# A change to a kernel

A Trainium2 kernel in raw Bass. Each change is traced through the code before it is run; then its result is given, and at the end why.

## The inputs

From the reference program:

~~~python
kernel_name = 'mk_dlrm_tower_d1_rec_r8_bdb8f2'
~~~

The reference program's inputs, by name, type and shape:

~~~text
dense_ctx: float32 [1024, 16]
ids: int32 [1024, 24]
tbl_0: float32 [125000, 16]
tbl_1: float32 [1000, 16]
tbl_2: float32 [1000, 16]
tbl_3: float32 [1000, 16]
tbl_4: float32 [1250, 16]
tbl_5: float32 [12500, 16]
tbl_6: float32 [1250, 16]
tbl_7: float32 [12500, 16]
tbl_8: float32 [125000, 16]
tbl_9: float32 [1250, 16]
tbl_10: float32 [1000, 16]
tbl_11: float32 [12500, 16]
tbl_12: float32 [12500, 16]
tbl_13: float32 [1000, 16]
tbl_14: float32 [12500, 16]
tbl_15: float32 [1250, 16]
tbl_16: float32 [1000, 16]
tbl_17: float32 [1250, 16]
tbl_18: float32 [125000, 16]
tbl_19: float32 [12500, 16]
tbl_20: float32 [125000, 16]
tbl_21: float32 [1250, 16]
tbl_22: float32 [12500, 16]
tbl_23: float32 [1000, 16]
W_top1: float32 [208, 512]
b_top1: float32 [512]
W_top2: float32 [512, 256]
b_top2: float32 [256]
W_top3: float32 [256, 1]
L0_rec_W0: float32 [576, 64]
L0_rec_W1: float32 [1536, 64]
L0_rec_W2: float32 [1536, 64]
~~~

## The kernel

This version passes the check below. Lines that stand in the diff are not repeated here, as marked.

~~~python
from contextlib import ExitStack
import numpy as np
import concourse.bass as bass
from concourse import mybir
F32 = mybir.dt.float32
F32R = mybir.dt.float32r
I32 = mybir.dt.int32
ALU = mybir.AluOpType
ACT = mybir.ActivationFunctionType
P = 128
BATCH, FEATURES, DIM, HIDDEN = 1024, 24, 16, 64
TILES = BATCH // P
CHUNK = 512
PAIR = 2 * CHUNK
# ... lines 15 to 27 stand in the diff
def dlrm_cin_tower(nc, ids, tables, w0, w0_mirror, w1, w2, top1, top1_bias, top2, top2_bias, top3,
                   dense_t, identity, select_h, same_sample, out):
    with ExitStack() as ctx:
        def sb(name, shape, dtype=F32):
            return ctx.enter_context(nc.sbuf_tensor(name, shape, dtype))
        def ps(name, shape):
            return ctx.enter_context(nc.psum_tensor(name, shape, F32))
        def sem(name):
            return ctx.enter_context(nc.semaphore(name))
        x0_rows = nc.dram_tensor("x0_rows", [TILES, (FEATURES + FB) * DIM, P], F32, kind="Internal").ap()
        x0_groups = nc.dram_tensor("x0_groups", [TILES, P, DIM, FEATURES], F32, kind="Internal").ap()
        x0_f = x0_rows.rearrange("s (f d) b -> s f (d b)", d=DIM)
        ids_all = sb("ids_all", [P, TILES, FEATURES], I32)
        ids_tile = sb("ids_tile", [P, FEATURES], I32)
        embedded = sb("embedded", [P, FEATURES * DIM])
        x0_t = sb("x0_t", [P, NI, P])
        x0_by_f = sb("x0_by_f", [P, 2, NI, PAIR])
        x0_by_g = sb("x0_by_g", [P, 2, NI, PAIR])
        x1_split = sb("x1_split", [P, 2, PAIR], F32R)
        products = sb("products", [P, RING, NI, PAIR])
        embedded_df = sb("embedded_df", [P, DIM, FEATURES])
# ... lines 49 to 87 stand in the diff
        x0_stored = sem("x0_stored")
        by_f_loaded = [sem("by_f_loaded_0"), sem("by_f_loaded_1")]
        by_g_loaded = [sem("by_g_loaded_0"), sem("by_g_loaded_1")]
        x0_grouped = sem("x0_grouped")
        w0_ready = sem("w0_ready")
        select_ready = sem("select_ready")
        squares_made = sem("squares_made")
        x1_made = sem("x1_made")
        x1_high = sem("x1_high")
        x1_low = sem("x1_low")
        x1_spread = sem("x1_spread")
# ... lines 99 to 159 stand in the diff
                nc.gpsimd.tensor_copy(ids_tile[:], ids_all[:, s, :]).then_inc(ids_ready, 1)
                pool.wait_ge(ids_ready, s + 1)
                pool.sem_inc(pool_passed, 1)
            def gather(features):
                for f in features:
# ... lines 165 to 171 stand in the diff
                pool.wait_ge(x1_high, 4 * s + 2 * c + 2)
                pool.wait_ge(x1_low, 4 * s + 2 * c + 2)
                done = 7 * s + 3 * c
                if not (isinstance(s, int) and s + c == 0):
                    pool.wait_ge(z1_step, done)
# ... lines 177 to 204 stand in the diff
                sum_d(s - 1, 1)
                gather(range(half, FEATURES))
                sum_d(s, 0)
            sum_d(TILES - 2, 1)
            sum_d(TILES - 1, 0)
            sum_d(TILES - 1, 1)
# ... lines 211 to 218 stand in the diff
                pe.wait_ge(squares_made, 2 * s + c + 1)
                for i in range(NI):
                    for u in range(2):
                        mm = nc.tensor.matmul(x1_ps[u * HIDDEN:(u + 1) * HIDDEN, :], w0_sb[:, i, :],
                                              x0_by_g[:, c, i, u * CHUNK:(u + 1) * CHUNK],
                                              start=(i == 0), stop=(i == NI - 1))
                mm.then_inc(x1_made, 1)
            def spread_x1(s, c, j):
                n = 8 * s + 4 * c + j
                if not (isinstance(s, int) and n < 2):
                    pe.wait_ge(products_made, n - 1)
                if j == 0:
                    pe.wait_ge(x1_high, 4 * s + 2 * c + 2)
                    pe.wait_ge(x1_low, 4 * s + 2 * c + 2)
                for u in range(2):
                    cols = slice(u * CHUNK, (u + 1) * CHUNK)
                    mm = nc.tensor.matmul(x1_by_h[:, j % 2, cols], select[:, j, :], x1_split[:, c, cols],
                                          start=True, stop=True)
                mm.then_inc(x1_spread, 1)
            def layer2(s, c, j):
                pe.wait_ge(products_made, 8 * s + 4 * c + j + 1)
                if j == 0 and not (isinstance(s, int) and 2 * s + c == 0):
                    pe.wait_ge(x2_copied, 4 * s + 2 * c)
                for i in range(NI):
                    for u in range(2):
                        mm = nc.tensor.matmul(x2_ps[u * HIDDEN:(u + 1) * HIDDEN, :], w1_sb[:, j, i, :],
# ... lines 245 to 255 stand in the diff
                columns = x2[:].rearrange("r (g b) d -> r g (b d)", b=GROUP)
# ... lines 257 to 371 stand in the diff
                dve.wait_ge(by_f_loaded[c], 48 * s + 48)
                dve.wait_ge(by_g_loaded[c], 48 * s + 48)
                nc.vector.tensor_tensor(x0_by_g[:, c], x0_by_f[:, c], x0_by_g[:, c],
                                        ALU.mult).then_inc(squares_made, 1)
            def product(s, c, j):
                n = 8 * s + 4 * c + j
                dve.wait_ge(x1_spread, n + 1)
                if not (isinstance(s, int) and n < RING):
                    dve.wait_ge(products_used, n + 1 - RING)
                spread = x1_by_h[:, j % 2, :].unsqueeze(1).broadcast_to([P, NI, PAIR])
                nc.vector.tensor_tensor(products[:, j % RING], x0_by_f[:, c], spread,
                                        ALU.mult).then_inc(products_made, 1)
            def low_part(s, c):
                dve.wait_ge(x1_high, 4 * s + 2 * c + 2)
                for u in range(2):
                    here, there = slice(u * HIDDEN, (u + 1) * HIDDEN), slice((1 - u) * HIDDEN, (2 - u) * HIDDEN)
# ... lines 388 to 395 stand in the diff
                product(s, c, 2)
# ... lines 397 to 424 stand in the diff
                act.wait_ge(x1_made, 2 * s + c + 1)
                if not (isinstance(s, int) and s == 0):
                    act.wait_ge(z1_step, 7 * s - 4 + 4 * c)
                    act.wait_ge(x1_spread, 8 * s - 4 + 4 * c)
                for u in range(2):
                    rows, cols = slice(u * HIDDEN, (u + 1) * HIDDEN), slice(u * CHUNK, (u + 1) * CHUNK)
                    nc.scalar.activation(x1_split[rows, c, cols], x1_ps[rows, :],
                                         ACT.Copy).then_inc(x1_high, 1)
# ... lines 433 to 535 stand in the diff
    for j in range(NJ):
        for h in range(HB):
            select_h[:, HB * j + h, j, h, :] = 1.0
    same_sample = np.repeat(np.eye(GROUP, dtype=np.float32), DIM, axis=0)
    return identity, select_h.reshape(P, NJ, P), same_sample
def kernel(**inputs):
    import concourse.bacc as bacc
    from concourse.bass_utils import run_bass_kernel_spmd
    x = {k: np.asarray(v) for k, v in inputs.items()}
    identity, select_h, same_sample = constants()
    w0 = x["L0_rec_W0"].reshape(FEATURES, FEATURES, HIDDEN)
    w0_rows = np.stack([np.roll(w0, -FB * i, axis=1)[FB * i:FB * i + FB, 0:HB] for i in range(NI)])
    w0_back = np.stack([np.roll(w0, -FB * i, axis=0)[0:HB, FB * i:FB * i + FB] for i in range(NI)])
    w0_back[:, 0:FB] = 0.0
    arrays = {
        "ids": x["ids"].reshape(TILES, P, FEATURES),
        "w0": w0_rows.transpose(2, 1, 0, 3).reshape(P, NI, HIDDEN),
        "w0_mirror": w0_back.transpose(1, 2, 0, 3).reshape(P, NI, HIDDEN),
        "w1": x["L0_rec_W1"].reshape(NI, FB, NJ, HB, HIDDEN).transpose(3, 1, 2, 0, 4).reshape(P, NJ, NI, HIDDEN),
        "w2": x["L0_rec_W2"].reshape(2, HALF_F, HIDDEN, HIDDEN).transpose(0, 2, 1, 3).reshape(P, HALF_F, HIDDEN),
        "top1": x["W_top1"], "top1_bias": x["b_top1"].reshape(M1, P).T,
        "top2": x["W_top2"], "top2_bias": x["b_top2"].reshape(M2, P).T,
        "top3": x["W_top3"].reshape(M2, P).T, "dense_t": x["dense_ctx"].T,
        "identity": identity, "select_h": select_h, "same_sample": same_sample,
    }
    names = [f"tbl_{f}" for f in range(FEATURES)]
    arrays.update({n: x[n] for n in names})
    arrays = {f"in_{k}": np.ascontiguousarray(v) for k, v in arrays.items()}
    nc = bacc.Bacc("TRN2", target_bir_lowering=False, num_devices=1)
    aps = {k[3:]: nc.dram_tensor(k, v.shape, mybir.dt.from_np(v.dtype), kind="ExternalInput").ap()
           for k, v in arrays.items()}
    out = nc.dram_tensor("out_y", (BATCH, 1), F32, kind="ExternalOutput").ap()
    dlrm_cin_tower(nc, aps["ids"], [aps[n] for n in names], aps["w0"], aps["w0_mirror"], aps["w1"],
                   aps["w2"], aps["top1"], aps["top1_bias"], aps["top2"], aps["top2_bias"], aps["top3"],
                   aps["dense_t"], aps["identity"], aps["select_h"], aps["same_sample"], out)
    result = run_bass_kernel_spmd(nc, [arrays], core_ids=[0])
    return result.results[0]["out_y"]
~~~

## The check

Each version is built for the chip and then run in the instruction-level simulator with its race detector on. The run must end, and the outputs must be finite and agree with the reference within bounds. A version can fail by a data race, a semaphore race, a deadlock, NaN or inf, wrong values, a read of memory that it has not written, or a refusal by the build. The simulator fills memory that was never written with NaN and refuses most reads of bytes that still belong to an earlier tile. The race detector takes semaphore waits and drains, with what follows from them, as order. Queue order serves between TensorE's matmuls and transposes, except in the row-tile case below; on another engine it does not order a compute instruction's write after an earlier compute instruction's read, whatever the distance. It also counts as data races, when nothing orders them, two engines on one PSUM bank and 32-partition quadrant, reads included; two matmuls from different row tiles of one tiling mode into one bank and quadrant; and two Pool instructions in which different Q7 cores both read or both write the same 16 partitions, the cores being counted from each operand's start partition. A wait on an engine's compute instruction covers its earlier compute instructions. Most reads of SBUF or PSUM bytes last written under another tensor's name are refused, padding included.

## Change 1, to the kernel above

~~~diff
--- before.py
+++ after.py
@@ -15,13 +15,14 @@
 COLUMNS = DIM * P
 FB, HB = 8, 16
 NI, NJ = FEATURES // FB, HIDDEN // HB
-RING = 2
+RING = 4
 GROUP = P // DIM
 GROUPS = P // GROUP
 BATCHES = 4
 PER_BATCH = GROUPS // BATCHES
 HALF_F = FEATURES // 2
-SLOTS = HALF_F + 1
+BLOCK = (HALF_F + 1) * GROUP
+HALF = TILES // 2
 TOP1, TOP2 = 512, 256
 N_DENSE = 16
 M1, M2 = TOP1 // P, TOP2 // P
@@ -49,39 +50,38 @@
         x2 = sb("x2", [HIDDEN, P, DIM])
         grouped_x2 = sb("grouped_x2", [P, GROUPS, HIDDEN])
         grouped_x0 = sb("grouped_x0", [P, GROUPS, FEATURES])
-        block_x0 = sb("block_x0", [P, GROUPS, 2, SLOTS, GROUP])
-        inter = sb("inter", [P, SLOTS, BATCH])
+        block_x0 = sb("block_x0", [P, GROUPS, 1 + FEATURES, GROUP])
+        inter = sb("inter", [P, HALF_F, CHUNK])
+        z23 = sb("z23", [P, BATCH])
         z1_a = sb("z1_a", [P, CHUNK])
-        z1_b = sb("z1_b", [P, 2 * P])
-        z1_c = sb("z1_c", [P, P])
         z1 = sb("z1", [P, BATCH])
+        z1_dense = sb("z1_dense", [HIDDEN + N_DENSE, BATCH])
+        upper = sb("upper", [HIDDEN, CHUNK])
         w0_sb = sb("w0_sb", [P, NI, HIDDEN])
-        w0_mirror_sb = sb("w0_mirror_sb", [P, NI, HIDDEN])
         w1_sb = sb("w1_sb", [P, NJ, NI, HIDDEN])
         w2_sb = sb("w2_sb", [P, HALF_F, HIDDEN])
-        top1_z1 = sb("top1_z1", [P, TOP1])
+        top1_z1_dense = sb("top1_z1_dense", [HIDDEN + N_DENSE, TOP1])
         top1_z23 = sb("top1_z23", [P, TOP1])
-        top1_dense = sb("top1_dense", [N_DENSE, TOP1])
         top2_sb = sb("top2_sb", [P, M1, TOP2])
         top3_sb = sb("top3_sb", [P, M2])
         bias1 = sb("bias1", [P, M1])
         bias2 = sb("bias2", [P, M2])
-        dense_sb = sb("dense_sb", [N_DENSE, BATCH])
         ident = sb("ident", [P, P])
-        select_f32 = sb("select_f32", [P, NJ, P])
         select = sb("select", [P, NJ, P], F32R)
         sample_mask = sb("sample_mask", [P, GROUP])
-        y_row = sb("y_row", [1, BATCH])
+        hidden1 = sb("hidden1", [P, M1, CHUNK])
+        hidden2 = sb("hidden2", [P, M2, CHUNK])
         x1_by_h = ps("x1_by_h", [P, 2, PAIR])
         x1_ps = ps("x1_ps", [P, CHUNK])
         x2_ps = ps("x2_ps", [P, CHUNK])
         group_ps = ps("group_ps", [P, 2, CHUNK])
-        spare = x0_by_f[:].rearrange("p a b c -> p (a b c)")
-        hidden1 = spare[:, 0:M1 * BATCH].rearrange("p (m b) -> p m b", m=M1)
-        hidden2 = spare[:, M1 * BATCH:(M1 + M2) * BATCH].rearrange("p (m b) -> p m b", m=M2)
+        select_f32 = hidden1[:, 0, :].rearrange("p (j q) -> p j q", j=NJ)
+        w0_mirror_sb = hidden2[:, 0, 0:NI * HIDDEN].rearrange("p (i o) -> p i o", i=NI)
+        y_row = hidden1[0:1, 0, :]
+        ids_loaded = sem("ids_loaded")
         loaded = sem("loaded")
-        gathered = sem("gathered")
         ids_ready = sem("ids_ready")
+        gathered = [sem(f"gathered_{i}") for i in range(NI)]
         x0_transposed = sem("x0_transposed")
         x0_t_copied = sem("x0_t_copied")
         x0_permuted = sem("x0_permuted")
@@ -99,61 +99,88 @@
         products_made = sem("products_made")
         products_used = sem("products_used")
         x2_copied = sem("x2_copied")
-        group_made = sem("group_made")
-        group_copied = sem("group_copied")
         block_ready = sem("block_ready")
         z1_step = sem("z1_step")
-        z3_made = sem("z3_made")
-        z3_copied = sem("z3_copied")
-        mlp_made = sem("mlp_made")
-        mlp_copied = sem("mlp_copied")
+        step_made = sem("step_made")
+        step_copied = sem("step_copied")
+        z1_moved, z1_added = sem("z1_moved"), sem("z1_added")
+        z3_moved, z3_added = sem("z3_moved"), sem("z3_added")
         stored = sem("stored")
         pe_passed, pool_passed = sem("pe_passed"), sem("pool_passed")
-        N_LOADS = 16
-        LOADED = 16 * 17
+        USUAL = (("T0", "T1"), ("T2", "T3"), ("I0",), ("I1",), ("I2",), ("I3",))
+        PLANS = {5: (("T0", "T1"), ("T2", "T3", "Z"), ("I0",), ("I1", "A0"), ("A1", "I2"), ("A2", "I3")),
+                 6: (("T0", "T1", "A3"), ("T2", "T3"), ("B0", "I0"), ("I1",), ("B1", "I2"), ("I3", "Y")),
+                 7: (("T0", "T1"), ("T2", "T3"), ("I0",), ("I1", "I2"), ("I3",), ()),
+                 8: (("T0", "T1", "T2", "T3", "I0", "I1", "I2", "I3",
+                      "Z", "A0", "A1", "A2", "A3", "B0", "B1", "Y"),)}
+        STEP = {}
+        for t in sorted(PLANS):
+            for name in (name for place in PLANS[t] for name in place):
+                STEP[t, name] = 2 * BATCHES * (min(PLANS) - 1) + len(STEP)
+        def step_number(t, name):
+            if (isinstance(t, int) and t in PLANS):
+                return STEP[t, name]
+            return 2 * BATCHES * (t - 1) + int(name[1]) + (BATCHES if name[0] == "I" else 0)
+        def step_bank(t, name):
+            number = step_number(t, name) if isinstance(t, int) else int(name[1])
+            return group_ps[:, number % 2, :]
+        def steps_at(t, place):
+            if isinstance(t, int) and t in PLANS:
+                return PLANS[t][place]
+            return () if isinstance(t, int) and t == 0 else USUAL[place]
+        LOADED = 16 * 15
         block = ctx.enter_context(nc.Block())
         @block.sync
         def _(sp):
+            sp.dma_start(ids_all[:], ids.rearrange("s p f -> p s f")).then_inc(ids_loaded, 16)
             for dst, src in (
-                (ids_all[:], ids.rearrange("s p f -> p s f")),
-                (ident[:], identity), (w0_sb[:], w0), (w0_mirror_sb[:], w0_mirror),
-                (select_f32[:], select_h), (w1_sb[:], w1), (sample_mask[:], same_sample),
-                (w2_sb[:], w2), (top1_z1[0:HIDDEN, :], top1[0:HIDDEN, :]),
-                (top1_z1[HIDDEN:P, :], top1[0:HIDDEN, :]),
+                (ident[:], identity), (w0_sb[:], w0), (w0_mirror_sb, w0_mirror),
+                (select_f32, select_h), (w1_sb[:], w1), (sample_mask[:], same_sample),
+                (w2_sb[:], w2), (top1_z1_dense[0:HIDDEN, :], top1[0:HIDDEN, :]),
                 (top1_z23[:], top1[HIDDEN:3 * HIDDEN, :]),
-                (top1_dense[:], top1[3 * HIDDEN:3 * HIDDEN + N_DENSE, :]),
+                (top1_z1_dense[HIDDEN:, :], top1[3 * HIDDEN:, :]),
                 (top2_sb[:], top2.rearrange("(k p) n -> p k n", p=P)), (top3_sb[:], top3),
-                (bias1[:], top1_bias), (bias2[:], top2_bias), (dense_sb[:], dense_t),
+                (bias1[:], top1_bias), (bias2[:], top2_bias), (z1_dense[HIDDEN:, :], dense_t),
             ):
                 sp.dma_start(dst, src).then_inc(loaded, 16)
-            def tile(s, first=False):
-                sp.wait_ge(x0_t_copied, s + 1)
-                sp.wait_ge(x0_permuted, s + 1)
+            def load_by_f(s, c, i):
+                sp.dma_start(x0_by_f[:, c, i, :],
+                             x0_f[s, FB * i:FB * i + FB, c * PAIR:(c + 1) * PAIR].unsqueeze(0)
+                             .broadcast_to([HB, FB, PAIR])).then_inc(by_f_loaded[c], 16)
+            def load_by_g(s, c, i):
+                sp.dma_start(x0_by_g[:, c, i, :],
+                             x0_f[s, FB * i:FB * i + HB, c * PAIR:(c + 1) * PAIR].unsqueeze(1)
+                             .broadcast_to([HB, FB, PAIR])).then_inc(by_g_loaded[c], 16)
+            for i in range(NI):
+                sp.wait_ge(x0_t_copied, i + 1)
+                sp.dma_start(x0_rows[0, i * P:(i + 1) * P, :], x0_t[:, i, :]).then_inc(x0_stored, 16)
+                if i == 0:
+                    sp.dma_start(x0_rows[0, FEATURES * DIM:, :], x0_t[:, 0, :]).then_inc(x0_stored, 16)
+                sp.wait_ge(x0_stored, 32 + 16 * i)
+                load_by_f(0, 0, i)
+                if i >= 1:
+                    load_by_g(0, 0, i - 1)
+            load_by_g(0, 0, NI - 1)
+            for i in range(NI):
+                load_by_f(0, 1, i)
+                load_by_g(0, 1, i)
+            sp.wait_ge(x0_permuted, 1)
+            sp.dma_start(x0_groups[0], embedded_df[:]).then_inc(x0_stored, 16)
+            with sp.Fori(1, TILES) as s:
+                sp.wait_ge(x0_t_copied, s + NI)
                 sp.dma_start(x0_rows[s, 0:FEATURES * DIM, :].rearrange("(i p) b -> p i b", p=P),
                              x0_t[:]).then_inc(x0_stored, 16)
                 sp.dma_start(x0_rows[s, FEATURES * DIM:, :], x0_t[:, 0, :]).then_inc(x0_stored, 16)
+                sp.wait_ge(x0_permuted, s + 1)
                 sp.dma_start(x0_groups[s], embedded_df[:]).then_inc(x0_stored, 16)
-                sp.wait_ge(x0_stored, 48 * s + 48)
+                sp.wait_ge(x0_stored, 48 * s + 80)
                 for c in range(2):
-                    cols = slice(c * PAIR, (c + 1) * PAIR)
-                    if not first:
-                        sp.wait_ge(x1_made, 2 * s - 1 + c)
+                    sp.wait_ge(x1_made, 2 * s - 1 + c)
                     for i in range(NI):
-                        sp.dma_start(x0_by_g[:, c, i, :],
-                                     x0_f[s, FB * i:FB * i + HB, cols].unsqueeze(1).broadcast_to([HB, FB, PAIR])
-                                     ).then_inc(by_g_loaded[c], 16)
-                    if not first:
-                        sp.wait_ge(products_made, 8 * s - 4 + 4 * c)
+                        load_by_g(s, c, i)
+                    sp.wait_ge(products_made, 8 * s - 4 + 4 * c)
                     for i in range(NI):
-                        sp.dma_start(x0_by_f[:, c, i, :],
-                                     x0_f[s, FB * i:FB * i + FB, cols].unsqueeze(0).broadcast_to([HB, FB, PAIR])
-                                     ).then_inc(by_f_loaded[c], 16)
-            tile(0, first=True)
-            with sp.Fori(1, TILES) as s:
-                tile(s)
-            sp.wait_ge(mlp_copied, 2 * M1 + 2 * M2 + 2)
-            sp.dma_start(out.rearrange("b o -> o b"), y_row[:]).then_inc(stored, 16)
-            sp.wait_ge(stored, 16)
+                        load_by_f(s, c, i)
         @block.gpsimd
         def _(pool):
             def copy_ids(s):
@@ -165,7 +192,7 @@
                     nc.gpsimd.indirect_dma_start(
                         out=embedded[:, f * DIM:(f + 1) * DIM], out_offset=None, in_=tables[f],
                         in_offset=bass.IndirectOffsetOnAxis(ap=ids_tile[:, f:f + 1], axis=0),
-                    ).then_inc(gathered, 16)
+                    ).then_inc(gathered[f // FB], 16)
             def sum_d(s, c):
                 part = x1_split[:, c, :].bitcast(F32)
                 total = z1[:, bass.ts(s, P)]
@@ -177,28 +204,28 @@
                 nc.gpsimd.tensor_tensor(z1_a[:], part[:, 0:CHUNK], part[:, CHUNK:PAIR],
                                         ALU.add).then_inc(z1_step, 1)
                 pool.wait_ge(z1_step, done + 1)
-                nc.gpsimd.tensor_tensor(z1_b[:], z1_a[:, 0:2 * P], z1_a[:, 2 * P:4 * P],
+                nc.gpsimd.tensor_tensor(z1_a[:, 0:2 * P], z1_a[:, 0:2 * P], z1_a[:, 2 * P:4 * P],
                                         ALU.add).then_inc(z1_step, 1)
                 pool.wait_ge(z1_step, done + 2)
                 if c == 0:
-                    nc.gpsimd.tensor_tensor(total, z1_b[:, 0:P], z1_b[:, P:2 * P],
+                    nc.gpsimd.tensor_tensor(total, z1_a[:, 0:P], z1_a[:, P:2 * P],
                                             ALU.add).then_inc(z1_step, 1)
                 else:
-                    nc.gpsimd.tensor_tensor(z1_c[:], z1_b[:, 0:P], z1_b[:, P:2 * P],
+                    nc.gpsimd.tensor_tensor(z1_a[:, 0:P], z1_a[:, 0:P], z1_a[:, P:2 * P],
                                             ALU.add).then_inc(z1_step, 1)
                     pool.wait_ge(z1_step, done + 3)
-                    nc.gpsimd.tensor_tensor(total, total, z1_c[:], ALU.add).then_inc(z1_step, 1)
+                    nc.gpsimd.tensor_tensor(total, total, z1_a[:, 0:P], ALU.add).then_inc(z1_step, 1)
             half = FEATURES // 2
-            pool.wait_ge(loaded, LOADED)
+            pool.wait_ge(ids_loaded, 16)
             copy_ids(0)
             gather(range(FEATURES))
-            pool.wait_ge(x0_transposed, 1)
+            pool.wait_ge(x0_transposed, NI)
             pool.wait_ge(x0_permuted, 1)
             copy_ids(1)
             gather(range(FEATURES))
             sum_d(0, 0)
             with pool.Fori(1, TILES - 1) as s:
-                pool.wait_ge(x0_transposed, s + 1)
+                pool.wait_ge(x0_transposed, s + NI)
                 pool.wait_ge(x0_permuted, s + 1)
                 copy_ids(s + 1)
                 gather(range(half))
@@ -211,8 +238,8 @@
         @block.tensor
         def _(pe):
             def transpose_x0(s):
-                pe.wait_ge(gathered, 16 * FEATURES * s + 16 * FEATURES)
                 for i in range(NI):
+                    pe.wait_ge(gathered[i], 16 * FB * s + 16 * FB)
                     mm = nc.tensor.transpose(x1_ps[:, i * P:(i + 1) * P], embedded[:, i * P:(i + 1) * P], ident[:])
                 mm.then_inc(x0_transposed, 1)
             def layer1(s, c):
@@ -245,11 +272,7 @@
                                               products[:, j % RING, i, u * CHUNK:(u + 1) * CHUNK],
                                               start=(j == 0 and i == 0), stop=(j == NJ - 1 and i == NI - 1))
                 mm.then_inc(products_used, 1)
-            def group_bank(s, m):
-                pe.wait_ge(group_copied, 8 * s + m + 1)
-                return group_ps[:, m % 2, :]
-            def transpose_groups(s, k):
-                bank = group_bank(s, k)
+            def transpose_groups(bank, s, k):
                 if k == 0:
                     pe.wait_ge(x2_copied, 4 * s + 4)
                 pe.sem_inc(pe_passed, 1)
@@ -257,115 +280,114 @@
                 for n in range(PER_BATCH):
                     mm = nc.tensor.transpose(bank[:, n * HIDDEN:(n + 1) * HIDDEN],
                                              columns[:, k * PER_BATCH + n, :], ident[0:HIDDEN, 0:HIDDEN])
-                mm.then_inc(group_made, 1)
-            def interact_groups(s, k):
-                bank = group_bank(s, BATCHES + k)
+                return mm
+            def interact_groups(bank, s, k):
                 pe.wait_ge(block_ready, 8 * s + 9)
-                width = SLOTS * GROUP
                 for n in range(PER_BATCH):
                     g = k * PER_BATCH + n
-                    for half in range(2):
-                        mm = nc.tensor.matmul(bank[half * HIDDEN:(half + 1) * HIDDEN, n * width:(n + 1) * width],
-                                              grouped_x2[:, g, :],
-                                              block_x0[:, g, half, :, :],
-                                              start=True, stop=True)
-                mm.then_inc(group_made, 1)
-            def tile(s, first=False, last=False):
-                spread_x1(s, 0, 2)
+                    nc.tensor.matmul(bank[0:HIDDEN, n * BLOCK:(n + 1) * BLOCK],
+                                     grouped_x2[:, g, :], block_x0[:, g, 0:1 + HALF_F, :],
+                                     start=True, stop=True)
+                    mm = nc.tensor.matmul(bank[HIDDEN:P, n * BLOCK + GROUP:(n + 1) * BLOCK],
+                                          grouped_x2[:, g, :], block_x0[:, g, 1 + HALF_F:, :],
+                                          start=True, stop=True)
+                return mm
+            def sum_z3(bank, u):
+                pe.wait_ge(step_copied, STEP[5 if u == 0 else 8, "Z"] + (1 if u == 0 else 2))
+                for t in range(HALF_F):
+                    half = t % 2
+                    mm = nc.tensor.matmul(bank[half * HIDDEN:(half + 1) * HIDDEN, :], w2_sb[:, t, :],
+                                          inter[:, t, :], start=(t < 2), stop=(t >= HALF_F - 2))
+                return mm
+            def mlp1(bank, u, m):
+                cols, units = slice(u * CHUNK, (u + 1) * CHUNK), slice(m * P, (m + 1) * P)
+                pe.wait_ge(z1_added, u + 1)
+                nc.tensor.matmul(bank, top1_z1_dense[:, units], z1_dense[:, cols], start=True, stop=False)
+                pe.wait_ge(z3_added, u + 1)
+                return nc.tensor.matmul(bank, top1_z23[:, units], z23[:, cols], start=False, stop=True)
+            def mlp2(bank, t, m):
+                pe.wait_ge(step_copied, STEP[t, "A3"] + 3)
+                for k in range(M1):
+                    mm = nc.tensor.matmul(bank, top2_sb[:, k, m * P:(m + 1) * P], hidden1[:, k, :],
+                                          start=(k == 0), stop=(k == M1 - 1))
+                return mm
+            def mlp3(bank, t):
+                pe.wait_ge(step_copied, STEP[t, "B1"] + 3)
+                for k in range(M2):
+                    mm = nc.tensor.matmul(bank[0:1, :], top3_sb[:, k:k + 1], hidden2[:, k, :],
+                                          start=(k == 0), stop=(k == M2 - 1))
+                return mm
+            def steps(t, place):
+                for name in steps_at(t, place):
+                    number, bank = step_number(t, name), step_bank(t, name)
+                    pe.wait_ge(step_copied, number + 1)
+                    if isinstance(t, int) and (t, "Z") in STEP and number == STEP[t, "Z"] + 2:
+                        pe.wait_ge(z3_added, 1 if t == 5 else 2)
+                    u, m = (1 if isinstance(t, int) and t == 8 else 0), int(name[1:] or 0)
+                    if name[0] == "T":
+                        mm = transpose_groups(bank, t - 1, m)
+                    elif name[0] == "I":
+                        mm = interact_groups(bank, t - 1, m)
+                    elif name == "Z":
+                        mm = sum_z3(bank, u)
+                    elif name[0] == "A":
+                        mm = mlp1(bank, u, m)
+                    elif name[0] == "B":
+                        mm = mlp2(bank, 8 if t == 8 else 6, m)
+                    else:
+                        mm = mlp3(bank, t)
+                    mm.then_inc(step_made, 1)
+            def tile(s, last=False):
+                if not last:
+                    transpose_x0(s + 1)
                 layer2(s, 0, 0)
-                if not last:
-                    transpose_x0(s + 1)
-                if not first:
-                    transpose_groups(s - 1, 0)
-                    transpose_groups(s - 1, 1)
                 spread_x1(s, 0, 3)
+                if not last:
+                    pe.wait_ge(x0_t_copied, s + 1 + NI)
+                layer1(s, 1)
+                steps(s, 0)
                 layer2(s, 0, 1)
-                if not last:
-                    pe.wait_ge(x0_t_copied, s + 2)
-                layer1(s, 1)
-                if not first:
-                    transpose_groups(s - 1, 2)
-                    transpose_groups(s - 1, 3)
+                steps(s, 1)
+                spread_x1(s, 1, 0)
                 layer2(s, 0, 2)
-                spread_x1(s, 1, 0)
                 spread_x1(s, 1, 1)
                 layer2(s, 0, 3)
                 spread_x1(s, 1, 2)
+                steps(s, 2)
                 layer2(s, 1, 0)
-                if not first:
-                    interact_groups(s - 1, 0)
-                    interact_groups(s - 1, 1)
                 spread_x1(s, 1, 3)
+                if not last:
+                    layer1(s + 1, 0)
+                steps(s, 3)
                 layer2(s, 1, 1)
-                if not last:
-                    layer1(s + 1, 0)
+                steps(s, 4)
+                if not last:
+                    spread_x1(s + 1, 0, 0)
                 layer2(s, 1, 2)
-                if not first:
-                    interact_groups(s - 1, 2)
-                if not last:
-                    spread_x1(s + 1, 0, 0)
+                if not last:
                     spread_x1(s + 1, 0, 1)
                 layer2(s, 1, 3)
-                if not first:
-                    interact_groups(s - 1, 3)
+                if not last:
+                    spread_x1(s + 1, 0, 2)
+                steps(s, 5)
             pe.wait_ge(loaded, LOADED)
-            transpose_x0(0)
+            for i, bank in enumerate((x1_ps, x2_ps, group_ps[:, 0, :])):
+                pe.wait_ge(gathered[i], 16 * FB)
+                nc.tensor.transpose(bank[:, 0:P], embedded[:, i * P:(i + 1) * P], ident[:]
+                                    ).then_inc(x0_transposed, 1)
             pe.wait_ge(w0_ready, 1)
             pe.wait_ge(select_ready, 1)
-            pe.wait_ge(x0_t_copied, 1)
+            pe.wait_ge(x0_t_copied, NI)
             layer1(0, 0)
-            spread_x1(0, 0, 0)
-            spread_x1(0, 0, 1)
-            tile(0, first=True)
-            with pe.Fori(1, TILES - 1) as s:
+            for j in range(NJ - 1):
+                spread_x1(0, 0, j)
+            tile(0)
+            with pe.Fori(1, HALF + 1) as s:
                 tile(s)
-            tile(TILES - 1, last=True)
-            for k in range(BATCHES):
-                transpose_groups(TILES - 1, k)
-            for k in range(BATCHES):
-                interact_groups(TILES - 1, k)
-            pe.wait_ge(group_copied, 8 * TILES + 2)
-            for t in range(HALF_F):
-                for u in range(2):
-                    mm = nc.tensor.matmul(x2_ps[u * HIDDEN:(u + 1) * HIDDEN, :], w2_sb[:, t, :],
-                                          inter[:, 1 + t, u * CHUNK:(u + 1) * CHUNK],
-                                          start=(t == 0), stop=(t == HALF_F - 1))
-            mm.then_inc(z3_made, 1)
-            def bank(n):
-                if n >= 4:
-                    pe.wait_ge(mlp_copied, n - 3)
-                return x1_by_h[:, (n // 2) % 2, (n % 2) * CHUNK:(n % 2 + 1) * CHUNK]
-            pe.wait_ge(z1_step, 7 * TILES)
-            pe.wait_ge(z3_copied, 2)
-            n = 0
-            for u in range(2):
-                cols = slice(u * CHUNK, (u + 1) * CHUNK)
-                for m in range(M1):
-                    to, units = bank(n), slice(m * P, (m + 1) * P)
-                    nc.tensor.matmul(to, top1_z1[:, units], z1[:, cols], start=True, stop=False)
-                    nc.tensor.matmul(to, top1_dense[:, units], dense_sb[:, cols], start=False, stop=False)
-                    nc.tensor.matmul(to, top1_z23[:, units], inter[:, 0, cols],
-                                     start=False, stop=True).then_inc(mlp_made, 1)
-                    n += 1
-            for u in range(2):
-                cols = slice(u * CHUNK, (u + 1) * CHUNK)
-                pe.wait_ge(mlp_copied, M1 * (u + 1))
-                for m in range(M2):
-                    to, units = bank(n), slice(m * P, (m + 1) * P)
-                    for k in range(M1):
-                        mm = nc.tensor.matmul(to, top2_sb[:, k, units], hidden1[:, k, cols],
-                                              start=(k == 0), stop=(k == M1 - 1))
-                    mm.then_inc(mlp_made, 1)
-                    n += 1
-            for u in range(2):
-                cols = slice(u * CHUNK, (u + 1) * CHUNK)
-                to = bank(n)
-                pe.wait_ge(mlp_copied, 2 * M1 + M2 * (u + 1))
-                for k in range(M2):
-                    mm = nc.tensor.matmul(to[0:1, :], top3_sb[:, k:k + 1], hidden2[:, k, cols],
-                                          start=(k == 0), stop=(k == M2 - 1))
-                mm.then_inc(mlp_made, 1)
-                n += 1
+            tile(5)
+            tile(6)
+            tile(7, last=True)
+            steps(8, 0)
         @block.vector
         def _(dve):
             def square(s, c):
@@ -388,8 +410,20 @@
                     cols = slice(u * CHUNK, (u + 1) * CHUNK)
                     nc.vector.tensor_tensor(x1_split[there, c, cols], x1_ps[here, :], x1_split[here, c, cols],
                                             ALU.subtract).then_inc(x1_low, 1)
-            def pair(s, c, nxt):
+            def add_z1(u):
+                cols = slice(u * CHUNK, (u + 1) * CHUNK)
+                dve.wait_ge(z1_moved, u + 1)
+                nc.vector.tensor_tensor(z1_dense[0:HIDDEN, cols], z1[0:HIDDEN, cols], upper[:],
+                                        ALU.add).then_inc(z1_added, 1)
+            def add_z3(u):
+                bank = step_bank(8 if u else 5, "Z")
+                dve.wait_ge(z3_moved, u + 1)
+                nc.vector.tensor_tensor(z23[HIDDEN:P, u * CHUNK:(u + 1) * CHUNK], bank[0:HIDDEN, :], upper[:],
+                                        ALU.add).then_inc(z3_added, 1)
+            def pair(s, c, nxt, mlp=False):
                 product(s, c, 0)
+                if mlp:
+                    add_z1(0)
                 product(s, c, 1)
                 if nxt is not None:
                     square(*nxt)
@@ -397,28 +431,36 @@
                 if nxt is not None:
                     low_part(*nxt)
                 product(s, c, 3)
+                if mlp:
+                    add_z3(0)
             dve.wait_ge(loaded, LOADED)
             nc.vector.tensor_tensor(w0_sb[HIDDEN:P], w0_sb[HIDDEN:P], w0_mirror_sb[HIDDEN:P],
                                     ALU.add).then_inc(w0_ready, 1)
-            nc.vector.tensor_copy(select[:], select_f32[:]).then_inc(select_ready, 1)
+            nc.vector.tensor_copy(select[:], select_f32).then_inc(select_ready, 1)
             square(0, 0)
             low_part(0, 0)
             pair(0, 0, (0, 1))
             pair(0, 1, (1, 0))
-            with dve.Fori(1, TILES - 1) as s:
+            with dve.Fori(1, HALF + 1) as s:
                 pair(s, 0, (s, 1))
                 pair(s, 1, (s + 1, 0))
-            pair(TILES - 1, 0, (TILES - 1, 1))
-            pair(TILES - 1, 1, None)
+            pair(5, 0, (5, 1), mlp=True)
+            pair(5, 1, (6, 0))
+            pair(6, 0, (6, 1))
+            pair(6, 1, (7, 0))
+            pair(7, 0, (7, 1))
+            pair(7, 1, None)
+            add_z1(1)
+            add_z3(1)
         @block.scalar
         def _(act):
             def copy_x0(s):
-                act.wait_ge(gathered, 16 * FEATURES * s + 16 * FEATURES)
-                if not (isinstance(s, int) and s == 0):
-                    act.wait_ge(x0_stored, 48 * s)
+                for i in range(NI):
+                    act.wait_ge(gathered[i], 16 * FB * s + 16 * FB)
+                act.wait_ge(x0_stored, 48 * s + 32)
                 nc.scalar.activation(embedded_df[:], embedded[:].rearrange("p (f d) -> p d f", d=DIM),
                                      ACT.Copy).then_inc(x0_permuted, 1)
-                act.wait_ge(x0_transposed, s + 1)
+                act.wait_ge(x0_transposed, s + NI)
                 nc.scalar.activation(x0_t[:], x1_ps[:, 0:NI * P].rearrange("p (i b) -> p i b", i=NI),
                                      ACT.Copy).then_inc(x0_t_copied, 1)
             def high_part(s, c):
@@ -433,103 +475,109 @@
             def copy_x2(s, c):
                 act.wait_ge(products_used, 8 * s + 4 * c + 4)
                 if c == 0 and not (isinstance(s, int) and s == 0):
-                    act.wait_ge(group_made, 8 * s - 4)
+                    act.wait_ge(step_made, step_number(s, "T3") + 1)
                 for u in range(2):
                     d0, dims = 8 * c + 4 * u, CHUNK // P
                     nc.scalar.activation(x2[:, :, d0:d0 + dims].rearrange("r b d -> r d b"),
                                          x2_ps[u * HIDDEN:(u + 1) * HIDDEN, :].rearrange("r (d b) -> r d b", d=dims),
                                          ACT.Copy).then_inc(x2_copied, 1)
-            def copy_grouped(s, k):
-                act.wait_ge(group_made, 8 * s + k + 1)
-                nc.scalar.activation(grouped_x2[:, k * PER_BATCH:(k + 1) * PER_BATCH, :],
-                                     group_ps[:, k % 2, 0:PER_BATCH * HIDDEN].rearrange(
-                                         "p (n r) -> p n r", n=PER_BATCH),
-                                     ACT.Copy).then_inc(group_copied, 1)
-            def block_diagonal(s, samples):
+            def block_diagonal(s):
                 act.wait_ge(x0_grouped, 16 * s + 16)
-                for b in samples:
-                    for half in range(2):
-                        ins = nc.scalar.activation(
-                            block_x0[:, :, half, 1:SLOTS, b],
-                            grouped_x0[:, :, half * HALF_F:(half + 1) * HALF_F],
-                            ACT.Copy, scale=sample_mask[:, b:b + 1])
-                    ins.then_inc(block_ready, 1)
+                for b in range(GROUP):
+                    nc.scalar.activation(block_x0[:, :, 1:, b], grouped_x0[:], ACT.Copy,
+                                         scale=sample_mask[:, b:b + 1]).then_inc(block_ready, 1)
             def load_groups(s, first=False):
-                act.wait_ge(x0_stored, 48 * s + 48)
+                act.wait_ge(x0_stored, 48 * s + 80)
                 if not first:
                     act.wait_ge(block_ready, 8 * s + 1)
                 act.dma_start(grouped_x0[:], x0_groups[s].rearrange("(g b) d f -> (b d) g f", b=GROUP)
                               ).then_inc(x0_grouped, 16)
-            def copy_interactions(s, k):
-                act.wait_ge(group_made, 8 * s + BATCHES + k + 1)
-                samples = inter[:, :, bass.ds(s * P + k * PER_BATCH * GROUP, PER_BATCH * GROUP)]
+            def copy_groups(bank, s, k):
+                return nc.scalar.activation(grouped_x2[:, k * PER_BATCH:(k + 1) * PER_BATCH, :],
+                                            bank[:, 0:PER_BATCH * HIDDEN].rearrange(
+                                                "p (n r) -> p n r", n=PER_BATCH), ACT.Copy)
+            def copy_interactions(bank, s, k):
+                first = k * PER_BATCH * GROUP
+                in_half = s % HALF if isinstance(s, int) else s
+                block = bank[:, 0:PER_BATCH * BLOCK].rearrange("p (n t b) -> p t n b", n=PER_BATCH, b=GROUP)
                 nc.scalar.activation(
-                    samples.rearrange("p t (n b) -> p t n b", n=PER_BATCH),
-                    group_ps[:, k % 2, 0:PER_BATCH * SLOTS * GROUP].rearrange(
-                        "p (n t b) -> p t n b", n=PER_BATCH, t=SLOTS),
-                    ACT.Copy).then_inc(group_copied, 1)
+                    z23[0:HIDDEN, bass.ds(s * P + first, PER_BATCH * GROUP)].rearrange(
+                        "p (n b) -> p n b", n=PER_BATCH), block[0:HIDDEN, 0], ACT.Copy)
+                return nc.scalar.activation(
+                    inter[:, :, bass.ds(in_half * P + first, PER_BATCH * GROUP)].rearrange(
+                        "p t (n b) -> p t n b", n=PER_BATCH), block[:, 1:], ACT.Copy)
+            def move_z1(u):
+                act.wait_ge(z1_step, 7 * HALF * (u + 1))
+                nc.scalar.activation(upper[:], z1[HIDDEN:P, u * CHUNK:(u + 1) * CHUNK],
+                                     ACT.Copy).then_inc(z1_moved, 1)
+            def move_z3(bank, u):
+                act.wait_ge(z1_added, u + 1)
+                act_moved = nc.scalar.activation(upper[:], bank[HIDDEN:P, :], ACT.Copy)
+                act_moved.then_inc(z3_moved, 1)
+                act.wait_ge(z3_moved, u + 1)
+                return act.sem_inc(step_copied, 1)
+            def relu(to, bank, bias, m):
+                return nc.scalar.activation(to[:, m, :], bank, ACT.Relu, bias=bias[:, m:m + 1])
+            def copies(t, place):
+                for name in steps_at(t, place):
+                    number, bank = step_number(t, name), step_bank(t, name)
+                    act.wait_ge(step_made, number + 1)
+                    u, m = (1 if isinstance(t, int) and t == 8 else 0), int(name[1:] or 0)
+                    if name[0] == "T":
+                        copy_groups(bank, t - 1, m).then_inc(step_copied, 1)
+                    elif name[0] == "I":
+                        copy_interactions(bank, t - 1, m).then_inc(step_copied, 1)
+                    elif name == "Z":
+                        move_z3(bank, u)
+                    elif name[0] == "A":
+                        relu(hidden1, bank, bias1, m).then_inc(step_copied, 1)
+                    elif name[0] == "B":
+                        relu(hidden2, bank, bias2, m).then_inc(step_copied, 1)
+                    else:
+                        nc.scalar.activation(y_row, bank[0:1, :], ACT.Copy).then_inc(step_copied, 1)
+                        act.wait_ge(step_copied, number + 3)
+                        act.dma_start(out.rearrange("b o -> o b")[:, u * CHUNK:(u + 1) * CHUNK], y_row
+                                      ).then_inc(stored, 16)
             def tile(s, first=False, last=False):
                 if not last:
                     copy_x0(s + 1)
+                if isinstance(s, int) and s == 5:
+                    move_z1(0)
+                high_part(s, 1)
+                copies(s, 0)
+                copies(s, 1)
                 if not first:
-                    copy_grouped(s - 1, 0)
-                    copy_grouped(s - 1, 1)
-                high_part(s, 1)
-                if not first:
-                    copy_grouped(s - 1, 2)
-                    copy_grouped(s - 1, 3)
-                    block_diagonal(s - 1, range(GROUP // 2))
+                    block_diagonal(s - 1)
                 copy_x2(s, 0)
-                if not first:
-                    block_diagonal(s - 1, range(GROUP // 2, GROUP))
+                copies(s, 2)
                 load_groups(s, first)
-                if not first:
-                    copy_interactions(s - 1, 0)
-                    copy_interactions(s - 1, 1)
                 if not last:
                     high_part(s + 1, 0)
-                if not first:
-                    copy_interactions(s - 1, 2)
+                copies(s, 3)
+                copies(s, 4)
+                if last:
+                    block_diagonal(s)
+                    move_z1(1)
                 copy_x2(s, 1)
-                if not first:
-                    copy_interactions(s - 1, 3)
+                copies(s, 5)
             act.wait_ge(loaded, LOADED)
-            act.sem_inc(group_copied, 2)
-            for half in range(2):
-                ins = nc.scalar.activation(block_x0[:, :, half, 0, :],
-                                           sample_mask[:].unsqueeze(1).broadcast_to([P, GROUPS, GROUP]), ACT.Copy)
-            ins.then_inc(block_ready, 1)
-            copy_x0(0)
+            act.sem_inc(step_copied, 2)
+            nc.scalar.activation(block_x0[:, :, 0, :], sample_mask[:].unsqueeze(1).broadcast_to([P, GROUPS, GROUP]),
+                                 ACT.Copy).then_inc(block_ready, 1)
+            for i, bank in enumerate((x1_ps, x2_ps, group_ps[:, 0, :])):
+                act.wait_ge(x0_transposed, i + 1)
+                nc.scalar.activation(x0_t[:, i, :], bank[:, 0:P], ACT.Copy).then_inc(x0_t_copied, 1)
+            nc.scalar.activation(embedded_df[:], embedded[:].rearrange("p (f d) -> p d f", d=DIM),
+                                 ACT.Copy).then_inc(x0_permuted, 1)
             high_part(0, 0)
             tile(0, first=True)
-            with act.Fori(1, TILES - 1) as s:
+            with act.Fori(1, HALF + 1) as s:
                 tile(s)
-            tile(TILES - 1, last=True)
-            for k in range(BATCHES):
-                copy_grouped(TILES - 1, k)
-            block_diagonal(TILES - 1, range(GROUP))
-            for k in range(BATCHES):
-                copy_interactions(TILES - 1, k)
-            act.wait_ge(z3_made, 1)
-            for u in range(2):
-                nc.scalar.activation(inter[HIDDEN:P, 0, u * CHUNK:(u + 1) * CHUNK],
-                                     x2_ps[u * HIDDEN:(u + 1) * HIDDEN, :], ACT.Copy).then_inc(z3_copied, 1)
-            n = 0
-            act.wait_ge(products_made, 8 * TILES)
-            for hidden, bias, count in ((hidden1, bias1, M1), (hidden2, bias2, M2)):
-                for u in range(2):
-                    for m in range(count):
-                        bank = x1_by_h[:, (n // 2) % 2, (n % 2) * CHUNK:(n % 2 + 1) * CHUNK]
-                        act.wait_ge(mlp_made, n + 1)
-                        nc.scalar.activation(hidden[:, m, u * CHUNK:(u + 1) * CHUNK], bank, ACT.Relu,
-                                             bias=bias[:, m:m + 1]).then_inc(mlp_copied, 1)
-                        n += 1
-            for u in range(2):
-                bank = x1_by_h[:, (n // 2) % 2, (n % 2) * CHUNK:(n % 2 + 1) * CHUNK]
-                act.wait_ge(mlp_made, n + 1)
-                nc.scalar.activation(y_row[:, u * CHUNK:(u + 1) * CHUNK], bank[0:1, :],
-                                     ACT.Copy).then_inc(mlp_copied, 1)
-                n += 1
+            tile(5)
+            tile(6)
+            tile(7, last=True)
+            copies(8, 0)
+            act.wait_ge(stored, 32)
 def constants():
     identity = np.eye(P, dtype=np.float32)
     select_h = np.zeros((2, HIDDEN, NJ, HB, FB), np.float32)
~~~

### Trace

1. The hunks, in order.
 - Constants: RING goes from 2 to 4; SLOTS goes, BLOCK = 104 and HALF = 4 come.
 - Buffers: `block_x0` is [P,16,25,8] and `inter` is [P,12,512]. `z23`, `z1_dense`, `upper`, `hidden1` and `hidden2` are new. `select_f32`, `w0_mirror_sb` and `y_row` become views of `hidden1`/`hidden2`.
 - Semaphores: `gathered` becomes three; `step_made`/`step_copied`, z1/z3 moved and added, and `ids_loaded` are new. PLANS/STEP number the steps.
 - SP: tile 0 is stored and loaded block by block, and the output store leaves this queue.
 - Pool: `z1_a` is summed in place.
 - PE: order changed; Z, A, B, Y steps use `group_ps`.
 - DVE: `add_z1`, `add_z3`.
 - ACT: `copies`, `move_z1`, `move_z3`, output DMA.

2. Does SBUF fit? Bytes per partition:
 - ids 768+96, `embedded` 1536, `x0_t` 1536: 3936.
 - by_f and by_g 49152: 53088. `x1_split` 8192: 61280. `products` 4·3·4096 = 49152: 110432.
 - `embedded_df` 1536, `x2` 8192, `grouped_x2` 4096, `grouped_x0` 1536: 125792.
 - `block_x0` 12800, `inter` 24576: 163168.
 - `z23` 4096, `z1_a` 2048, `z1` 4096, `z1_dense` 4096, `upper` 2048: 179552.
 - weights 768+3072+3072+2048+2048+4096+8: 194664.
 - biases 24, `ident` 512, `select` 2048, mask 32: 197280.
 - `hidden1` 8192, `hidden2` 4096: 209568.
 
 The usable space is about 208 KiB, so about 3,200 bytes remain. PSUM is 4+1+1+2 = 8 banks.

3. Do the load counts agree? The `loaded` list has 15 entries and LOADED = 16·15. `ids_all` has its own semaphore, which Pool awaits. DVE reads the two aliased views after `loaded`, under the same tensor names. The relus that later overwrite them follow PE's waits on `w0_ready` and `select_ready`.

4. SP counts. In the first tile `x0_stored` runs 32, 48, 64, and 80 after the groups store; each `wait_ge(x0_stored, 32 + 16 * i)` equals everything issued by then. `load_by_g(0, 0, i - 1)` needs feature blocks i-1 and i, both landed; the last needs the wrap rows, stored at i = 0. Tile 1 reaches 128 = 48+80. `copy_x0(1)` waits for 80 and `copy_x0(2)` for 128, so `x0_t` and `embedded_df` are free before rewriting. The x0 counters start at 3 for transposes and copies and at 1 for permutes, as `s + NI` and `s + 1` expect.

5. Can the main pipeline stall? In a middle tile, spread n = 8s+3 needs products 8s+2, and DVE makes those before `square(s,1)`. `layer1(s,1)` then frees `high_part`, `low_part` and product 3. Product 8s+4 needs `products_used` 8s+1, met by `layer2(s,0,0)`. `layer1(s+1,0)` needs square (s+1,0), whose loads need products 8s+4 and `x1_made` 2s+1. Spread(s+1,0,2) needs product 8s+9, which needs used 8s+5, already supplied. Prologue spread 2 needs product 1. No cycle appears.

6. Steps and banks. Loop steps are 0..31. At t=5, T0..T3 are 32..35, Z 36, I0 37, I1 38, A0 39, A1 40, I2 41, A2 42, I3 43. At t=6, A3 is 46, B0 49, B1 52, Y 55. Tile 7 takes 56..63. At t=8, T0..I3 are 64..71, Z 72, A0 73, Y 79. The initial 2 plus `wait_ge(step_copied, number + 1)` means step number-2 was copied, so the bank is free.

7. Does Z leave its bank too early? ACT bumps `step_copied` before DVE reads `bank[0:HIDDEN]`. The next user of that bank is step 38 or 74, and `number == STEP[t, "Z"] + 2` adds the wait on `z3_added`. ACT's own read is covered by its `z3_moved` wait. The gap is shut for both halves.

8. Can the z chain deadlock? `move_z1(0)` needs `z1_step` 28, from `sum_d(3,1)` in Pool trip 4. `add_z1(0)` comes after product(5,0,0), and PE reaches `transpose_x0(6)` without it. `add_z3(0)` follows product(5,0,3), which is enough for PE and ACT to reach Z. At the end, 56 equals 7·8. `upper` is rewritten after `add_z3(0)` through PE's `z3_added` wait and ACT's later `step_made` wait, and `move_z3` awaits `z1_added`.

9. Interactions. Four blocks take 416 columns. The upper half is written from column 8, and `block[:, 1:]` reads just those, so no unwritten PSUM is read. `inter` for tile 4 overwrites columns that Z(36) read; ACT waited `step_made` 37 first. The two sums of Z use different quadrants, with start at t = 0 and t = 1. `z1_dense` as one K = 80 operand matches weight rows 0..63 and 192..207.

10. Is `y_row` free when rewritten? `y_row = hidden1[0:1, 0, :]`. At step 55 ACT writes it, waits `step_copied` 58, and issues `act.dma_start(out...[0:512], y_row).then_inc(stored, 16)`. At step 73 `relu(hidden1, bank, bias1, 0)` writes `hidden1[:, 0, :]`, which contains partition 0 and the same 512 words. That write must follow the DMA's read.

11. Which wait orders it? `stored` is awaited only by the final `act.wait_ge(stored, 32)`, after `copies(8, 0)`. Step 73's waits are `step_made` 74 and those inside `move_z3`; none descends from `stored`. ACT's program order covers the issue of the DMA, not its read.

12. Does the later ACT-queue DMA help? `load_groups(7)` is issued after the first output store, and `block_diagonal(7)` awaits `x0_grouped` 128. The Trainium skill, on DMA bandwidth and descriptors, says completion is not FIFO per issuing engine, yet within one SDMA engine's queue a later completed descriptor implies earlier ones finished reading. On the chip that may protect the bytes when both DMAs use the same engines. The check counts semaphore waits and drains, though, and no semaphore of the first store is awaited before the relu. This is the weak point of the finding, but no printed wait closes it.

13. Remaining places: `hidden2` at t=8 is rewritten after Y(55) was made. Pool's in-place sums are separated by `z1_step` waits.

14. Forecast: space, counts, banks and progress hold. The one access left without a completion wait is the t=8 A0 relu over `hidden1` row 0, against the first output DMA's read of `y_row`. A data race is the most likely first failure; it would pass only if the later load on ACT's DMA queue is accepted as order.

Verdict before the run: it fails with a data race (chance of passing: 36 in 100).

### Result

The version passed the check.

## Why change 1 passed

A near version failed with a semaphore race:

~~~text
SemaphoreRace: Activation (I-1799) waits for semaphore $101 loaded >= 224, which can be met by SP (I-53) (incremented it to 16), SP (I-54) (incremented it to 32), SP (I-55) (incremented it to 48), SP (I-56) (incremented it to 64), SP (I-57) (incremented it to 80), SP (I-58) (incremented it to 96), SP (I-59) (incremented it to 112), SP (I-60) (incremented it to 128), SP (I-61) (incremented it to 144), SP (I-62) (incremented it to 160), SP (I-63) (incremented it to 176), SP (I-64) (incremented it to 192), SP (I-65) (incremented it to 208), SP (I-66) (incremented it to 224) and also by SP (I-54) (incremented it to 32), SP (I-55) (incremented it to 48), SP (I-56) (incremented it to 64), SP (I-57 [cut]
~~~

From that version to this one (the hunks that bear on the fault; 5 others are left out):

~~~diff
--- before.py
+++ after.py
@@ -129,5 +129,5 @@
                 return PLANS[t][place]
             return () if isinstance(t, int) and t == 0 else USUAL[place]
-        LOADED = 16 * 14
+        LOADED = 16 * 15
         block = ctx.enter_context(nc.Block())
         @block.sync
~~~

The easiest place to break is the startup count. The new `for dst, src in (` list holds 15 transfers, two fewer than before, because `ids_all` moved to `ids_loaded` and the second load of `top1[0:HIDDEN, :]` is gone, and `LOADED = 16 * 15` is 240, the value reached only when all have landed.

The near version waited for `16 * 14`, which is 224. Its message says Activation's wait for `loaded >= 224` can be met by SP I-53 to I-66, and also by a set that starts at I-54. Any one of the 15 loads may still be in flight. The message supplies the deciding rule; the Trainium skill's page on DMA bandwidth and descriptors agrees that an intermediate count does not tell which bytes have landed.

The other close place is `y_row`. After the first output DMA, ACT's queue carries `load_groups(7)`, and `block_diagonal(7)` waits `x0_grouped` for 128, all eight group loads, before step 73's relu rewrites `hidden1`. The same skill page says a later descriptor's completion in one engine's queue means earlier ones have finished reading. A 128-partition tile gives k = 16, so its engines include those of the 512-element row. That the checker takes this order is likely, inferred from the pass.

On a chip. No chip run of this version is shown, and a pass in the simulator leaves that open.

The trace in hindsight. Step 12 went wrong. It found the wait that orders the read, `act.wait_ge(x0_grouped, 16 * s + 16)` at s = 7, then dismissed it because no wait names `stored`. It assumed that the checker ignores what follows from a semaphore wait on a later DMA of the same queue, though the check counts waits "with what follows from them". Working out k for the later load (16) would have shown that its completion covers the earlier read on every engine.

Step 11 named only `step_made` and the waits inside `move_z3`, passing over `block_diagonal(7)`; step 12's "no printed wait closes it" is therefore false. Step 14 carried this into the forecast.

Step 3 did close the near version's fault: 15 entries against `16 * 15`. The other recounted sums, 209568 bytes and steps 46, 49, 52, 55, 73 and 79, hold.

To carry over. When loads are added to or removed from a group with one semaphore, recount the transfers against the waited total. For a buffer rewritten after an outgoing DMA, look for a full wait on a later DMA of the same queue whose engines include the earlier one's: it covers the earlier read.
